# A change to a kernel

A Trainium2 kernel in raw Bass. Each change is traced through the code before it is run; then its result is given, and at the end why.

## The inputs

From the reference program:

~~~python
kernel_name = 'mk_hybrid_d1_jaxref_r8_d2a28d'
~~~

The reference program's inputs, by name, type and shape:

~~~text
L0_attn_a_x: float32 [32, 256, 128]
L0_attn_a_W_qkv: float32 [384, 128]
L0_attn_a_b_qkv: float32 [384]
L0_attn_a_W_out: float32 [128, 128]
L0_attn_a_b_out: float32 [128]
L0_attn_b_Wq: float32 [128, 128]
L0_attn_b_Wk: float32 [128, 128]
L0_attn_b_Wv: float32 [128, 128]
L0_attn_b_Wp: float32 [128, 128]
L0_attn_b_pos_emb_k: float32 [256, 8]
L0_ffn_gate_w: float32 [32, 128]
L0_ffn_gate_bias: float32 [32]
L0_ffn_w_gate: float32 [32, 64, 128]
L0_ffn_w_up: float32 [32, 64, 128]
L0_ffn_w_down: float32 [32, 128, 64]
L0_ffn_sh_gate: float32 [128, 128]
L0_ffn_sh_up: float32 [128, 128]
L0_ffn_sh_down: float32 [128, 128]
~~~

## The kernel

This version passes the check below. Parts that the changes do not touch are left out, as marked.

~~~python
import concourse.bass as bass
from concourse import mybir
from contextlib import ExitStack
BATCH, T, D = 32, 256, 128
P = 128
HALVES = T // P
H = 16
HD = D // H
TOPK = int(T * 0.3)
NE, NI = 32, 64
EB = NE * NI // P
NBLK = EB + 1
NG, GSZ = 8, NE // 8
# ... lines 14 to 16 left out
J = 16
A = T // J
HG = 8
VW = HD + 1
EPS = 1e-5
SCALE_A = float(D) ** -0.5
SCALE_B = float(HD) ** -0.5
# ... lines 24 to 26 left out
class Own:
    def __init__(self, eng, sem):
        self.eng, self.sem, self.n = eng, sem, 0
    def mark(self, ins):
        ins.then_inc(self.sem, 1)
        self.n += 1
        return self.n
    def need(self, n):
        self.eng.wait_ge(self.sem, n)
    def link(self, ins):
        self.need(self.mark(ins))
    def end(self):
        if self.n == 0:
            return
        self.need(self.n)
        self.eng.sem_clear(self.sem)
        self.n = 0
def build(nc, x, W_qkv, b_qkv, W_out, b_out, Wq, Wk, Wv, Wp, pos, gate_w, gate_bias,
# ... lines 45 to 49 left out
    AX = mybir.AxisListType.X
    ctx = ExitStack()
    with ctx:
        def sb(name, shape, dt=f32):
            return ctx.enter_context(nc.sbuf_tensor(name, shape, dt))
        def sem(name):
            return ctx.enter_context(nc.semaphore(name))
        bank = [ctx.enter_context(nc.psum_tensor(f"bank{i}", [P, 512], f32)) for i in range(8)]
        misc = bank[6:8]
        xres = sb("xres", [P, BATCH * HALVES, D])
        ident = sb("ident", [P, P])
# ... lines 61 to 67 left out
        wqT = sb("wqT", [P, D])
        wqT_a = sb("wqT_a", [P, D])
        wkT_a = sb("wkT_a", [P, D])
        wkT = sb("wkT", [P, D])
        wvbT = sb("wvbT", [P, D])
        wpT = sb("wpT", [P, D])
        px = sb("px", [P, T + (A - 1) * J])
        mask_h16 = sb("mask_h16", [P, H])
# ... lines 76 to 83 left out
        half_pow = sb("half_pow", [P, HALVES])
        eps_t = sb("eps_t", [P, HALVES])
        stats = sb("stats", [P, HALVES, 6])
        mv = sb("mv", [P, HALVES, 2])
        vareps = sb("vareps", [P, HALVES])
        rstd = sb("rstd", [P, HALVES])
        xn = sb("xn", [P, HALVES, D])
        xT = sb("xT", [P, T])
        mx = sb("mx", [P, HALVES, 8])
        mlast = sb("mlast", [P, HALVES, 8])
        nb = sb("nb", [P, 2, HALVES])
        work = sb("work", [P, HALVES, T])
        prob = sb("prob", [P, 2, HALVES, T])
        pT = sb("pT", [P, 2, HALVES, T])
        rinv = sb("rinv", [P, HALVES * H])
        onrm = sb("onrm", [P, HALVES, D])
        oT = sb("oT", [P, T])
        sctx = ctx.enter_context(ExitStack())
        def sb_setup(name, shape):
            return sctx.enter_context(nc.sbuf_tensor(name, shape, f32))
# ... lines 104 to 229 left out
        def norm_dve(dve, own, b, s):
            rows = xres[:, bass.ds(b * HALVES, HALVES), :]
# ... lines 232 to 242 left out
        def norm_pool(pool, own, b, s):
            pool.wait_ge(s["mv"], b + 1)
            own.link(pool.tensor_tensor(vareps[:, :], mv[:, :, 1], eps_t[:, :], ALU.add))
            pool.tensor_tensor(rstd[:, :], vareps[:, :], half_pow[:, :], ALU.pow).then_inc(s["rstd"], 1)
            own.end()
        def sems(tag, names):
            return {n: sem(f"{tag}_{n}") for n in names.split()}
# ... lines 250 to 257 left out
        def ab(name, shape, dt=f32):
            return actx.enter_context(nc.sbuf_tensor(name, shape, dt))
# ... lines 260 to 302 left out
        S = bank[0:3]
        PT = bank[3:5]
        O = bank[5]
        o_all = O[:, 0:HALVES * H * VW].rearrange("p (n w) -> p n w", w=VW)
        def runs(t, lag=0, n=GROUPS):
            return not isinstance(t, int) or 0 <= t - lag < n
        def wait(eng, sm, v):
            if not (isinstance(v, int) and v <= 0):
                eng.wait_ge(sm, v)
        M0, M1 = misc
        USES = ({"v": 0, "xT": -1, "oT": 2, "q0": -1, "q1": -1, "k0": -1, "k1": -1, "qn": -1},
                {"f0": 1, "n0": 2, "y": 2, "f1": 1, "n1": 1, "ktok": -1, "qtok": -1, "gram": -1, "mom": -1})
        def before(m, b, what):
            order = USES[m]
            first = sum(lag == -1 for lag in order.values())
# ... lines 318 to 326 left out
        def signs(t, what, tiles=GT):
# ... lines 328 to 351 left out
        with nc.Block() as block:
# ... lines 353 to 369 left out
                    pool.tensor_tensor(rstd[:, :], vareps[:, :], half_pow[:, :], ALU.pow).then_inc(s["rstd"], 1)
# ... lines 371 to 393 left out
            def _(pe):
# ... lines 395 to 400 left out
                def turn_x(b, n):
                    pe.wait_ge(s["xn"], b + 1)
                    use0(n)
                    for h in range(HALVES):
                        last = nc.tensor.transpose(M0[:, h * P:(h + 1) * P], xn[:, h, :], ident[:, :])
                    last.then_inc(s["m0"], 1)
                def project(m, n):
                    use0(n)
                    for j in range(2):
                        last = nc.tensor.matmul(M0[:, j * T:(j + 1) * T], wqkT[:, m // 2, 2 * (m % 2) + j, :],
                                                (xT if m < 2 else xTc)[:, :], start=True, stop=True)
                    last.then_inc(s["m0"], 1)
                def values(n):
                    use0(n)
                    for h in range(HALVES):
                        nc.tensor.matmul(M0[:, h * P:(h + 1) * P], xT[:, h * P:(h + 1) * P], wvT[:, :], start=True, stop=False)
                        last = nc.tensor.matmul(M0[:, h * P:(h + 1) * P], ones1[:, :], bv[:, :], start=False, stop=True)
                    last.then_inc(s["m0"], 1)
                def queries(n):
                    use0(n)
                    nc.tensor.matmul(M0[:, 0:T], wqT_a[:, :], xT[:, :], start=True, stop=True).then_inc(s["m0"], 1)
# ... lines 422 to 449 left out
                def scores(t, h, u):
                    g = 8 * (u % 2) + h
                    par = u // 2 % 2
                    wait(pe, s["evac"], GT * t + (-2, 0)[h] if h < 2 else GT * t + 2 * h - 4)
                    r = slice(PAD32 * (g % 4), PAD32 * (g % 4) + HD)
                    for i in range(HALVES):
                        last = nc.tensor.matmul(S[h % 3][:, i * T:(i + 1) * T], q4[r, par, g // 4, i * P:(i + 1) * P],
                                                k4[r, par, g // 4, :], start=True, stop=True)
                    last.then_inc(s["scores"], 1)
                scores(0, 0, 0)
                scores(0, 1, 0)
                def step(t, b, u):
# ... lines 462 to 467 left out
                        nc.tensor.matmul(M1[0:1, 0:GT], ones128[:, :], fail[:, :], start=True, stop=True).then_inc(s["m1"], 1)
                    def turn(h):
                        wait(pe, s["p"], 8 * (t - 2) + h + 1)
                        for i in range(HALVES):
                            for k in range(HALVES):
                                last = nc.tensor.transpose(PT[h % 2][:, k * T + i * P:k * T + (i + 1) * P],
                                                           prob[:, h % 2, i, k * P:(k + 1) * P], ident[:, :])
                        last.then_inc(s["pused"], 1)
                    def weigh(h):
# ... lines 477 to 492 left out
                    def turn_o():
                        pe.wait_ge(s["on"], t - 2)
                        use0(m0_before(bb, "oT"))
                        for i in range(HALVES):
                            last = nc.tensor.transpose(M0[:, i * P:(i + 1) * P], onrm[:, i, :], ident[:, :])
                        last.then_inc(s["m0"], 1)
                    def project_o():
                        wait(pe, s["m0c"], m0_before(bb, "oT") + 1)
                        use1(m1_before(bb, "y"))
                        for i in range(HALVES):
                            nc.tensor.matmul(M1[:, i * P:(i + 1) * P], oT[:, i * P:(i + 1) * P], woT[:, :], start=True, stop=False)
                            last = nc.tensor.matmul(M1[:, i * P:(i + 1) * P], ones1[:, :], bo[:, :], start=False, stop=True)
                        last.then_inc(s["m1"], 1)
# ... lines 506 to 533 left out
                    if even and front:
                        wait(pe, s["m0c"], m0_before(bb, "k1") + 1)
# ... lines 536 to 547 left out
            def _(act):
                own = Own(act, s["aown"])
                act.wait_ge(s["inid"], 32)
                def take_x(n):
                    wait(act, s["m0"], n + 1)
                    own.link(nc.scalar.activation(xT[:, :], M0[:, 0:T], ACT.Copy, accum_out=xsum[:, 0:1]))
                    own.link(nc.scalar.mul(xsum[:, 1:2], xsum[:, 0:1], -1.0 / T))
                    nc.scalar.activation(xTc[:, :], xT[:, :], ACT.Identity, bias=xsum[:, 1:2]).then_inc(s["m0c"], 1)
                def take_q(m, par, n):
                    wait(act, s["m0"], n + 1)
# ... lines 558 to 563 left out
                    last.then_inc(s["m0c"], 1)
                def take_v(slot, n):
                    wait(act, s["m0"], n + 1)
                    nc.scalar.copy(vaug4[:, slot, :, :, 0:HD].rearrange("p t h d -> p (t h) d"),
                                   M0[:, 0:T].rearrange("p (n d) -> p n d", d=HD)).then_inc(s["m0c"], 1)
                def take_qn(n):
                    wait(act, s["m0"], n + 1)
                    nc.scalar.activation(qnat[:, :], M0[:, 0:T], ACT.Identity, bias=bnat[:, 0:1]).then_inc(s["m0c"], 1)
# ... lines 572 to 576 left out
                def exponentials(t, h, u):
# ... lines 578 to 582 left out
                    last.then_inc(s["exp"], 1)
                def step(t, b, u):
# ... lines 585 to 594 left out
                    if runs(t, 3):
                        wait(act, s["pv"], 8 * (t - 2))
                        nc.scalar.copy(osum[:, :, :].rearrange("p c i -> p (c i)"), O[:, :]).then_inc(s["oc"], 1)
                    def copy_pt(h):
                        wait(act, s["pused"], 8 * (t - 2) + h + 1)
                        wait(act, s["pv"], 8 * (t - 2) + h - 1)
                        nc.scalar.copy(pT[:, h % 2, :, :].rearrange("p t i -> p (t i)"), PT[h % 2][:, :]).then_inc(s["pt"], 1)
# ... lines 602 to 605 left out
                    for h in range(9):
# ... lines 607 to 624 left out
                        if even and h == 3 and runs(bb, 2, BATCH):
                            wait(act, s["m0"], m0_before(bb, "oT") + 1)
                            nc.scalar.copy(oT[:, :], M0[:, 0:T]).then_inc(s["m0c"], 1)
# ... lines 628 to 636 left out
            def _(dve):
# ... lines 638 to 642 left out
                dve.wait_ge(s["ini"], 3)
                def statistics(b):
                    for h in range(HALVES):
                        n = own.mark(V.bn_stats(stats[:, h, :], xrow(b, h)))
                    own.need(n)
                    for h in range(HALVES):
                        n = V.bn_aggr(mv[:, h, :], stats[:, h, :])
                    n.then_inc(s["mv"], 1)
                def xrow(b, h):
                    if isinstance(b, int):
                        return xres[:, b * HALVES + h, :]
                    return xres[:, bass.ds(b * HALVES + h, 1), :].rearrange("p a d -> p (a d)")
                def normed(b):
                    dve.wait_ge(s["rstd"], b + 1)
                    for h in range(HALVES):
                        n = V.tensor_scalar(xn[:, h, :], xrow(b, h), mv[:, h, 0:1], rstd[:, h:h + 1], ALU.subtract, ALU.mult)
                    n.then_inc(s["xn"], 1)
                def take_k(n):
                    wait(dve, s["m1"], n + 1)
                    V.tensor_copy(ktok[:, :, :].rearrange("p i d -> p (i d)"), M1[:, 0:T]).then_inc(s["m1c"], 1)
                def take_qr(n):
                    wait(dve, s["m1"], n + 1)
                    V.tensor_copy(qtok[:, :, :].rearrange("p i d -> p (i d)"), M1[:, 0:T]).then_inc(s["m1c"], 1)
                def take_g(n):
                    wait(dve, s["m1"], n + 1)
                    V.tensor_tensor(gram[:, :], M1[:, 0:P], mask_bd[:, :, :].rearrange("p h d -> p (h d)"), ALU.mult).then_inc(s["m1c"], 1)
                def take_mom(b, n):
                    wait(dve, s["m1"], n + 1)
                    wait(dve, s["m1c"], n - 1)
                    V.tensor_tensor(prod[:, :, :].rearrange("p n d -> p (n d)"), M1[:, 0:T], qtok[:, :, :].rearrange("p i d -> p (i d)"),
                                    ALU.mult).then_inc(s["m1c"], 1)
                    wait(dve, s["m1c"], n + 1)
                    own.link(V.tensor_reduce(var[:, :], prod[:, :, :], AX, ALU.add))
                    V.tensor_scalar(var[:, :], var[:, :], 0.0, None, ALU.max).then_inc(s["var"], 1)
                def guess(b, par):
# ... lines 678 to 680 left out
                    dve.sem_inc(s["u0"], 2)
# ... lines 682 to 688 left out
                def step(t, b, u):
# ... lines 690 to 695 left out
                    def evac(h):
                        if not runs(t, -1):
                            return
                        wait(dve, s["scores"], 8 * (t + 1) + h + 1)
# ... lines 700 to 706 left out
                    def judge():
                        V.tensor_scalar(fail[:, :], fine[:, z2, :], -1.0, 1.0, ALU.mult, ALU.add).then_inc(s["failed"], 1)
# ... lines 709 to 726 left out
                    def move(k, done, prev, out):
                        if runs(t):
# ... lines 729 to 732 left out
                            V.tensor_tensor(out, prev, tmp[:, :], ALU.add).then_inc(s[done], 1)
                    def normalise():
                        n1 = m1_before(bb, "n0" if even else "n1")
                        wait(dve, s["m1"], n1 + 1)
# ... lines 737 to 739 left out
                        V.tensor_tensor(onrm[:, :, :].rearrange("p i (h d) -> p i h d", d=HD)[:, :, q:q + 8, :], sums[:, :, :, 0:HD],
                                        rinv8[:, :, :].unsqueeze(3).to_broadcast([P, HALVES, 8, HD]), ALU.mult).then_inc(s["m1c"], 1)
                        wait(dve, s["m1c"], n1 + 1)
                        dve.sem_inc(s["on"], 1)
                    def check_flags():
                        n1 = m1_before(bb, "f0" if even else "f1")
                        wait(dve, s["m1"], n1 + 1)
                        V.tensor_copy(flags[:, 0:GT], M1[0:1, 0:GT]).then_inc(s["m1c"], 1)
                        wait(dve, s["m1c"], n1 + 1)
                        own.link(V.tensor_reduce(flags[:, GT:GT + 1], flags[:, 0:GT], AX, ALU.max))
                        redo(dve, V, z2)
                        dve.sem_inc(s["okay"], 1)
                    def probabilities(h):
                        if not runs(t, 2):
                            return
                        wait(dve, s["exp"], 8 * (t - 2) + h + 1)
                        wait(dve, s["pused"], 8 * (t - 2) + h - 1)
# ... lines 757 to 765 left out
                    for h in range(8):
# ... lines 767 to 793 left out
                        if h == 6 and even and tail:
                            wait(dve, s["m1"], m1_before(bb, "y") + 1)
                            for i in range(HALVES):
                                n = V.tensor_tensor(xrow(bb - 2, i), xrow(bb - 2, i), M1[:, i * P:(i + 1) * P], ALU.add)
                            n.then_inc(s["m1c"], 1)
# ... lines 799 to 814 left out
                    if u == 3:
                        dve.sem_inc(s["gate"], 1)
# ... lines 817 to 852 left out
        m1 = sb("m1", [P, HALVES * NG])
# ... lines 854 to 861 left out
        def xrow(b, h):
            if isinstance(b, int):
                return xres[:, b * HALVES + h, :]
            return xres[:, bass.ds(b * HALVES + h, 1), :].rearrange("p a d -> p (a d)")
        def wait(eng, sm, v):
            if not (isinstance(v, int) and v <= 0):
                eng.wait_ge(sm, v)
        def experts(tag):
            s = sems(tag, "mv rstd xn m mc gu th gm hid lg comb yused own pown gate")
# ... lines 871 to 873 left out
            SLOT = {"p1": 0, "p2": 1, "p3": 3, "xT": 4, "p4": 5, "rt": 6, "p5": 7, "p6": 9, "p7": 11, "cT": 15, "p0": 16}
            AHEAD = ("xT", "rt", "cT", "p0")
            def use(b, what):
                order = [w for w in SLOT if not (isinstance(b, int) and b == BATCH - 1 and w in AHEAD)]
                return 4 + len(SLOT) * b + order.index(what)
# ... lines 879 to 891 left out
            with nc.Block() as block:
                @block.gpsimd
                def _(pool):
                    own = Own(pool, s["pown"])
                    def deviation(b):
                        pool.wait_ge(s["mv"], b + 1)
                        own.link(pool.tensor_tensor(vareps[:, :], mv[:, :, 1], eps_t[:, :], ALU.add))
                        pool.tensor_tensor(rstd[:, :], vareps[:, :], half_pow[:, :], ALU.pow).then_inc(s["rstd"], 1)
                    deviation(0)
                    own.end()
                    def batch(b, par, more):
                        for e in range(EB):
                            pool.wait_ge(s["mc"], 4 + len(SLOT) * b if e < 2 else use(b, f"p{e // 2}") + 1)
                            wait(pool, s["lg"], NBLK * b + e - 3 if e >= NBUF else NBLK * b + e - 4)
                            pool.wait_ge(s["gm"], products(b, e) + 1)
                            pool.tensor_tensor(hid[:, e % NBUF, :], g_m[:, e % NBUF, :],
                                               cbs[:, e // 2 % NBUF, e % 2 * T:(e % 2 + 1) * T], ALU.mult).then_inc(s["hid"], 1)
                            if e == 1 and more:
                                deviation(b + 1)
                    all_batches(pool, batch, own.end)
                @block.tensor
                def _(pe):
# ... lines 914 to 918 left out
                    def turn_x(b, n):
                        pe.wait_ge(s["xn"], b + 1)
                        wait(pe, s["mc"], n)
                        for h in range(HALVES):
                            last = nc.tensor.transpose(M[:, h * P:(h + 1) * P], xn[:, h, :], ident[:, :])
                        last.then_inc(s["m"], 1)
# ... lines 925 to 941 left out
                    def down(b, e, par):
                        if e == 0:
                            wait(pe, s["yused"], b - 1)
# ... lines 945 to 959 left out
                    def batch(b, par, more):
# ... lines 961 to 986 left out
                def _(act):
# ... lines 988 to 990 left out
                    def take(b, par, w, n):
# ... lines 992 to 1009 left out
                    def batch(b, par, more):
# ... lines 1011 to 1025 left out
                def _(dve):
# ... lines 1027 to 1029 left out
                    def statistics(b):
                        dve.sem_inc(s["gate"], 1)
                        for h in range(HALVES):
                            n = own.mark(V.bn_stats(stats[:, h, :], xrow(b, h)))
                        own.need(n)
                        for h in range(HALVES):
                            n = V.bn_aggr(mv[:, h, :], stats[:, h, :])
                        n.then_inc(s["mv"], 1)
                    def normed(b):
                        dve.wait_ge(s["rstd"], b + 1)
                        for h in range(HALVES):
                            n = V.tensor_scalar(xn[:, h, :], xrow(b, h), mv[:, h, 0:1], rstd[:, h:h + 1], ALU.subtract, ALU.mult)
                        n.then_inc(s["xn"], 1)
                    def router(b, n_rt):
# ... lines 1044 to 1052 left out
                        return [
# ... lines 1054 to 1061 left out
                            lambda: [V.tensor_tensor(gsc[:, :, 0:NG], m1[:, :].rearrange("p (h g) -> p h g", h=HALVES),
                                                     m2[:, :].rearrange("p (h g) -> p h g", h=HALVES), ALU.add)],
# ... lines 1064 to 1067 left out
                            lambda: [V.tensor_tensor(by_group, by_group, gm[:, :, :].unsqueeze(3).to_broadcast([P, HALVES, NG, GSZ]), ALU.mult)],
                            lambda: [V.tensor_scalar(sc_[:, :, :], sc_[:, :, :], 0.0, None, ALU.add)],
# ... lines 1070 to 1072 left out
                            lambda: [V.tensor_scalar(wsum[:, :], wsum[:, :], 1e-20, None, ALU.add)],
                            lambda: [V.reciprocal(wsum[:, :], wsum[:, :])],
                            lambda: [V.tensor_scalar(comb[:, h, :], comb[:, h, :], wsum[:, h:h + 1], 0.5 * ROUTED_SCALE, ALU.mult, ALU.mult) for h in H2],
                            lambda: [V.tensor_copy(pieces[:, :, 0, :], comb[:, :, :])],
                            lambda: [V.tensor_tensor(rest[:, :, :], comb[:, :, :], pieces[:, :, 0, :], ALU.subtract)],
                            lambda: [V.tensor_copy(pieces[:, :, 1, :], rest[:, :, :])],
                            lambda: [V.tensor_tensor(pieces[:, :, 2, :], rest[:, :, :], pieces[:, :, 1, :], ALU.subtract)],
                        ]
                    def run(f):
                        if own.n:
                            own.need(own.n)
                        for i in f():
                            own.mark(i)
                    def done():
                        own.need(own.n)
                        dve.sem_inc(s["comb"], 1)
                    statistics(0)
                    normed(0)
                    for f in router(0, 1):
                        run(f)
                    done()
                    own.end()
                    FIRST, EACH = 8, 4
                    def add_y(b, par):
                        dve.wait_ge(s["lg"], NBLK * (b + 1))
                        for h in range(HALVES):
                            n = V.tensor_tensor(xrow(b, h), xrow(b, h), Y[par][h][:, 0:D], ALU.add)
                        n.then_inc(s["yused"], 1)
                    def batch(b, par, more):
                        steps = router(b + 1, use(b, "rt")) if more else []
                        at = 0
                        for e in range(NBLK):
                            def some(k):
                                nonlocal at
                                if e >= FIRST:
                                    for _ in range(k):
                                        if at < len(steps):
                                            run(steps[at])
                                            at += 1
                            some(1)
                            g = GU[e % 3]
                            dve.wait_ge(s["th"], products(b, e) + 1)
                            wait(dve, s["gm"], products(b, e) - 1)
                            n = own.mark(V.scalar_tensor_tensor(g_s[:, e % 3, :], th[:, e % 3, :], 1.0, g[:, 0:T], ALU.add, ALU.mult))
                            some(1)
                            own.need(n)
                            if e < EB:
                                wait(dve, s["hid"], EB * b + e - 3)
                            else:
                                wait(dve, s["lg"], NBLK * b)
                            V.tensor_tensor(g_m[:, e % NBUF if e < EB else NBUF, :], g_s[:, e % 3, :], g[:, T:2 * T], ALU.mult).then_inc(s["gm"], 1)
                            some(EACH - 2)
                            if more and e == 0:
                                statistics(b + 1)
                            if more and e == 3:
                                normed(b + 1)
                            if at == len(steps) and at:
                                done()
                                steps, at = [], 0
                            if e == 2 and not (isinstance(b, int) and b == 0):
                                add_y(b - 1, 1 - par)
                    all_batches(dve, batch, own.end)
# ... lines 1135 to 1291 stand in the diff
            @block.sync
            def _(sp):
                for c in range(4):
                    n = BATCH * HALVES // 4
                    sp.dma_start(out_dram[:, c * n:(c + 1) * n, :], xres[:, c * n:(c + 1) * n, :]).then_inc(s_out, 16)
                sp.wait_ge(s_out, 16 * 4)
_INS = ['L0_attn_a_x', 'L0_attn_a_W_qkv', 'L0_attn_a_b_qkv', 'L0_attn_a_W_out', 'L0_attn_a_b_out',
        'L0_attn_b_Wq', 'L0_attn_b_Wk', 'L0_attn_b_Wv', 'L0_attn_b_Wp', 'L0_attn_b_pos_emb_k',
        'L0_ffn_gate_w', 'L0_ffn_gate_bias', 'L0_ffn_w_gate', 'L0_ffn_w_up', 'L0_ffn_w_down',
        'L0_ffn_sh_gate', 'L0_ffn_sh_up', 'L0_ffn_sh_down']
def kernel(**inputs):
    import numpy as _np
    import concourse.bacc as _bacc
    from concourse import mybir as _mybir
    from concourse.bass_utils import run_bass_kernel_spmd as _run
    nc = _bacc.Bacc("TRN2", target_bir_lowering=False, num_devices=1)
    arrays, args = {}, []
    for name in _INS:
        a = _np.ascontiguousarray(inputs[name])
        arrays[f"in_{name}_dram"] = a
        args.append(nc.dram_tensor(f"in_{name}_dram", a.shape, _mybir.dt.from_np(a.dtype), kind="ExternalInput").ap())
    args.append(nc.dram_tensor("out_0_dram", (BATCH, T, D), _mybir.dt.float32, kind="ExternalOutput").ap())
    build(nc, *args)
    r = _run(nc, [arrays], core_ids=[0])
    return r.results[0]["out_0_dram"]
~~~

## The check

Each version is built for the chip and then run in the instruction-level simulator with its race detector on. The run must end, and the outputs must be finite and agree with the reference within bounds. A version can fail by a data race, a semaphore race, a deadlock, NaN or inf, wrong values, a read of memory that it has not written, or a refusal by the build. The simulator fills memory that was never written with NaN and refuses most reads of bytes that still belong to an earlier tile. The race detector takes semaphore waits and drains, with what follows from them, as order. Queue order serves between TensorE's matmuls and transposes, except in the row-tile case below; on another engine it does not order a compute instruction's write after an earlier compute instruction's read, whatever the distance. It also counts as data races, when nothing orders them, two engines on one PSUM bank and 32-partition quadrant, reads included; two matmuls from different row tiles of one tiling mode into one bank and quadrant; and two Pool instructions in which different Q7 cores both read or both write the same 16 partitions, the cores being counted from each operand's start partition. A wait on an engine's compute instruction covers its earlier compute instructions. Most reads of SBUF or PSUM bytes last written under another tensor's name are refused, padding included.

## Change 1, to the kernel above

~~~diff
--- before.py
+++ after.py
@@ -1135,157 +1135,281 @@
                     add_y(BATCH - 1, 1)
                     dve.wait_ge(s["yused"], BATCH)
         experts("f1")
-        wqrep = sb("wqrep", [P, H, P])
-        vaug = sb("vaug", [P, HALVES, H, VW])
-        q1 = sb("q1", [P, A, HG, J])
-        q2 = sb("q2", [P, A, H, J])
-        qTb = sb("qTb", [P, T])
-        kTb = sb("kTb", [P, T])
-        pTb = sb("pTb", [P, 2, HALVES, HG, P])
-        mxb = sb("mxb", [P, 2, HALVES])
-        s = sems("b", "mv rstd xn tr cp yused q1 rep q2 scores nmax sdve sact pused pt pv on y own pown gate2 vini")
+        bctx = ctx.enter_context(ExitStack())
+        def bb_(name, shape):
+            return bctx.enter_context(nc.sbuf_tensor(name, shape, f32))
+        wqrep = bb_("wqrep", [P, H, P])
+        vaug = bb_("vaug", [P, 2, HALVES, H, VW])
+        q1 = bb_("q1", [P, 2, A, HG, J])
+        q2 = bb_("q2", [P, A, H, J])
+        xTb = bb_("xTb", [P, T])
+        qTb = bb_("qTb", [P, T])
+        kTb = bb_("kTb", [P, 2, T])
+        pTb = bb_("pTb", [P, 2, HALVES, HG, P])
+        mxb = bb_("mxb", [P, 2, HALVES])
+        s = sems("b", "mv rstd xn m0 m0c m1 m1c q1 scores smax nmax exp pused pt pv on yused ini own pown gate")
         PAIRS = H
+        S = bank[0:2]
+        PT = bank[2:4]
+        O = bank[4]
+        M0, M1 = bank[5], bank[6]
+        o_all = O[:, 0:HALVES * H * VW].rearrange("p (n w) -> p n w", w=VW)
+        SLOT0 = {"xT'": 5, "qk'": 6, "oT": 6, "v'": 7}
+        SLOT1 = {"r5": 0, "r6": 2, "r7": 4, "y": 7, "r0'": 8, "r1'": 9, "r2'": 10, "r3'": 12, "r4'": 14}
+        FIRST0, FIRST1 = 3, 5
+        def use(slots, first, b, what):
+            static = isinstance(b, int)
+            order = [w for w in slots if not (static and (b == 0 and w in ("oT", "y") or b == BATCH - 1 and w[-1] == "'"))]
+            return first + len(slots) * b - (0 if static and b == 0 else 1) + order.index(what)
+        def batches(eng, batch, end):
+            batch(0, 0, False, True)
+            end()
+            with eng.Fori(0, BATCH // 2 - 1) as i:
+                for v in range(2):
+                    batch(i * 2 + (1 + v), (1 + v) % 2, True, True)
+                    end()
+            batch(BATCH - 1, 1, True, False)
+            end()
+        LAST0 = use(SLOT0, FIRST0, BATCH - 1, "oT") + 1
+        LAST1 = use(SLOT1, FIRST1, BATCH - 1, "y") + 1
         with nc.Block() as block:
             @block.gpsimd
             def _(pool):
                 own = Own(pool, s["pown"])
-                with pool.Fori(0, BATCH) as b:
-                    norm_pool(pool, own, b, s)
+                def deviation(b):
+                    pool.wait_ge(s["mv"], b + 1)
+                    own.link(pool.tensor_tensor(vareps[:, :], mv[:, :, 1], eps_t[:, :], ALU.add))
+                    pool.tensor_tensor(rstd[:, :], vareps[:, :], half_pow[:, :], ALU.pow).then_inc(s["rstd"], 1)
+                    own.end()
+                deviation(0)
+                with pool.Fori(0, BATCH - 1) as b:
+                    deviation(b + 1)
             @block.tensor
             def _(pe):
-                pe.sem_inc(s["pv"], 2)
-                pe.sem_inc(s["pused"], 2)
-                with pe.Fori(0, BATCH) as b:
+                def turn_x(b, n):
                     pe.wait_ge(s["xn"], b + 1)
+                    wait(pe, s["m0c"], n)
                     for h in range(HALVES):
-                        last = nc.tensor.transpose(misc[0][:, h * P:(h + 1) * P], xn[:, h, :], ident[:, :])
-                    last.then_inc(s["tr"], 1)
-                    pe.wait_ge(s["yused"], b + 1)
-                    pe.wait_ge(s["cp"], 4 * b + 1)
-                    nc.tensor.matmul(misc[1][:, 0:T], wqT[:, :], xT[:, :], start=True, stop=True)
-                    nc.tensor.matmul(misc[1][:, T:2 * T], wkT[:, :], xT[:, :], start=True, stop=True).then_inc(s["tr"], 1)
+                        last = nc.tensor.transpose(M0[:, h * P:(h + 1) * P], xn[:, h, :], ident[:, :])
+                    last.then_inc(s["m0"], 1)
+                def project(n):
+                    wait(pe, s["m0c"], n)
+                    nc.tensor.matmul(M0[:, 0:T], wqT[:, :], xTb[:, :], start=True, stop=True)
+                    nc.tensor.matmul(M0[:, T:2 * T], wkT[:, :], xTb[:, :], start=True, stop=True).then_inc(s["m0"], 1)
+                def values(n):
+                    wait(pe, s["m0c"], n)
                     for h in range(HALVES):
-                        last = nc.tensor.matmul(misc[0][:, h * P:(h + 1) * P], xT[:, h * P:(h + 1) * P], wvbT[:, :], start=True, stop=True)
-                    last.then_inc(s["tr"], 1)
-                    for r in range(H // 2):
-                        if r >= 2:
-                            pe.wait_ge(s["q2"], H // 2 * b + r - 1)
+                        last = nc.tensor.matmul(M0[:, h * P:(h + 1) * P], xTb[:, h * P:(h + 1) * P], wvbT[:, :], start=True, stop=True)
+                    last.then_inc(s["m0"], 1)
+                def repeat(r, n):
+                    wait(pe, s["m1c"], n)
+                    for i in range(2):
+                        last = nc.tensor.matmul(M1[:, i * T:(i + 1) * T], wqrep[:, 2 * r + i, :], xTb[:, :], start=True, stop=True)
+                    last.then_inc(s["m1"], 1)
+                def scores(b, u, par):
+                    wait(pe, s["exp"], PAIRS * b + u - 1)
+                    hg = u // 8
+                    for i in range(2):
+                        a = 8 * ((u // 4) % 2) + 2 * (u % 4) + i
+                        o = S[u % 2][:, i * T:(i + 1) * T]
+                        r = slice(64 * hg, 64 * hg + 64)
+                        nc.tensor.matmul(o, q1[r, par, a, :, :], kTb[r, par, :], start=True, stop=False)
+                        last = nc.tensor.matmul(o, q2[:, a, hg * HG:(hg + 1) * HG, :], px[:, (A - 1 - a) * J:(A - 1 - a) * J + T],
+                                                start=False, stop=True)
+                    last.then_inc(s["scores"], 1)
+                def turn(b, u):
+                    pe.wait_ge(s["exp"], PAIRS * b + u + 1)
+                    wait(pe, s["pt"], PAIRS * b + u - 1)
+                    for t in range(HALVES):
                         for i in range(2):
-                            last = nc.tensor.matmul(PT[r % 2][:, i * T:(i + 1) * T], wqrep[:, 2 * r + i, :], xT[:, :], start=True, stop=True)
-                        last.then_inc(s["rep"], 1)
-                    pe.wait_ge(s["q2"], H // 2 * b + H // 2)
-                    pe.wait_ge(s["q1"], b + 1)
-                    pe.wait_ge(s["cp"], 4 * b + 3)
-                    def scores(u):
-                        pe.wait_ge(s["sdve"], PAIRS * b + u + 1)
-                        pe.wait_ge(s["sact"], PAIRS * b + u + 1)
-                        hg = u // 8
-                        for i in range(2):
-                            a = 8 * ((u // 4) % 2) + 2 * (u % 4) + i
-                            o = S[u % 3][:, i * T:(i + 1) * T]
-                            r = slice(64 * hg, 64 * hg + 64)
-                            nc.tensor.matmul(o, q1[r, a, :, :], kTb[r, :], start=True, stop=False)
-                            last = nc.tensor.matmul(o, q2[:, a, hg * HG:(hg + 1) * HG, :], px[:, (A - 1 - a) * J:(A - 1 - a) * J + T],
-                                                    start=False, stop=True)
-                        last.then_inc(s["scores"], 1)
-                    def weigh(g):
+                            o = PT[u % 2][:, t * T:(t + 1) * T].rearrange("p (h i j) -> p h i j", h=HG, i=2)[:, :, i, :]
+                            last = nc.tensor.transpose(o, prob[:, u % 2, i, t * P:(t + 1) * P], ident[:, :])
+                    last.then_inc(s["pused"], 1)
+                def weigh(b, par, g, j):
+                    if j == 0:
                         pe.wait_ge(s["pt"], PAIRS * b + 4 * g + 4)
-                        hg, i = g // 2, g % 2
-                        for h in range(HG):
-                            for t in range(HALVES):
-                                o = (i * H + hg * HG + h) * VW
-                                last = nc.tensor.matmul(O[:, o:o + VW], pTb[:, g % 2, t, h, :], vaug[:, t, hg * HG + h, :],
-                                                        start=(t == 0), stop=(t == HALVES - 1))
+                    if g == 0 and j == 0:
+                        wait(pe, s["on"], b)
+                    hg, i = g // 2, g % 2
+                    for h in (2 * j, 2 * j + 1):
+                        for t in range(HALVES):
+                            o = (i * H + hg * HG + h) * VW
+                            last = nc.tensor.matmul(O[:, o:o + VW], pTb[:, g % 2, t, h, :], vaug[:, par, t, hg * HG + h, :],
+                                                    start=(t == 0), stop=(t == HALVES - 1))
+                    if j == 3:
                         last.then_inc(s["pv"], 1)
-                    for u in range(3):
-                        scores(u)
+                def turn_o(b, n):
+                    pe.wait_ge(s["on"], b + 1)
+                    wait(pe, s["m0c"], n)
+                    for i in range(HALVES):
+                        last = nc.tensor.transpose(M0[:, i * P:(i + 1) * P], onrm[:, i, :], ident[:, :])
+                    last.then_inc(s["m0"], 1)
+                def project_o(n0, n1):
+                    pe.wait_ge(s["m0c"], n0)
+                    wait(pe, s["m1c"], n1)
+                    for i in range(HALVES):
+                        last = nc.tensor.matmul(M1[:, i * P:(i + 1) * P], oT[:, i * P:(i + 1) * P], wpT[:, :], start=True, stop=True)
+                    last.then_inc(s["m1"], 1)
+                turn_x(0, 0)
+                project(1)
+                values(2)
+                pe.wait_ge(s["ini"], 2)
+                for r in range(5):
+                    repeat(r, r)
+                pe.wait_ge(s["m1c"], 4)
+                pe.wait_ge(s["q1"], 1)
+                pe.wait_ge(s["m0c"], 3)
+                scores(0, 0, 0)
+                scores(0, 1, 0)
+                def batch(b, par, prev, more):
                     for u in range(PAIRS):
-                        pe.wait_ge(s["sact"], PAIRS * b + u + 4)
-                        if u >= 2:
-                            pe.wait_ge(s["pt"], PAIRS * b + u - 1)
-                        for t in range(HALVES):
-                            for i in range(2):
-                                o = PT[u % 2][:, t * T:(t + 1) * T].rearrange("p (h i j) -> p h i j", h=HG, i=2)[:, :, i, :]
-                                last = nc.tensor.transpose(o,
-                                                           prob[:, u % 2, i, t * P:(t + 1) * P], ident[:, :])
-                        last.then_inc(s["pused"], 1)
-                        if u + 3 < PAIRS:
-                            scores(u + 3)
-                        if u % 4 == 1 and u > 4:
-                            weigh(u // 4 - 1)
-                    weigh(3)
-                    pe.wait_ge(s["on"], b + 1)
-                    for i in range(HALVES):
-                        last = nc.tensor.transpose(misc[0][:, i * P:(i + 1) * P], onrm[:, i, :], ident[:, :])
-                    last.then_inc(s["tr"], 1)
-                    pe.wait_ge(s["cp"], 4 * b + 4)
-                    for i in range(HALVES):
-                        last = nc.tensor.matmul(misc[1][:, i * P:(i + 1) * P], oT[:, i * P:(i + 1) * P], wpT[:, :], start=True, stop=True)
-                    last.then_inc(s["y"], 1)
+                        g, j = (u - 5) // 4, (u - 5) % 4
+                        if u >= 5:
+                            weigh(b, par, g, j)
+                        elif u >= 1 and prev:
+                            weigh(b - 1, 1 - par, 3, u - 1)
+                        for w in [w for w, at in SLOT0.items() if at == u]:
+                            if w == "oT" and prev:
+                                turn_o(b - 1, use(SLOT0, FIRST0, b, w))
+                            elif w[-1] == "'" and more:
+                                n = use(SLOT0, FIRST0, b, w)
+                                {"xT'": lambda: turn_x(b + 1, n), "qk'": lambda: project(n), "v'": lambda: values(n)}[w]()
+                        for w in [w for w, at in SLOT1.items() if at == u]:
+                            if w == "y":
+                                if prev:
+                                    project_o(use(SLOT0, FIRST0, b, "oT") + 1, use(SLOT1, FIRST1, b, w))
+                            elif more or w[-1] != "'":
+                                repeat(int(w[1]), use(SLOT1, FIRST1, b, w))
+                        turn(b, u)
+                        if u == PAIRS // 2 - 2:
+                            pe.wait_ge(s["m1c"], use(SLOT1, FIRST1, b, "r7") + 1)
+                        if u == PAIRS - 2 and more:
+                            pe.wait_ge(s["m1c"], use(SLOT1, FIRST1, b, "r3'") + 1)
+                            pe.wait_ge(s["q1"], b + 2)
+                            pe.wait_ge(s["m0c"], use(SLOT0, FIRST0, b, "v'") + 1)
+                        if u + 2 < PAIRS:
+                            scores(b, u + 2, par)
+                        elif more:
+                            scores(b + 1, u + 2 - PAIRS, 1 - par)
+                batches(pe, batch, lambda: None)
+                for j in range(4):
+                    weigh(BATCH - 1, 1, 3, j)
+                turn_o(BATCH - 1, LAST0)
+                project_o(LAST0 + 1, LAST1)
             @block.scalar
             def _(act):
-                act.sem_inc(s["sact"], 3)
-                act.wait_ge(s["vini"], 1)
-                with act.Fori(0, BATCH) as b:
-                    act.wait_ge(s["tr"], 4 * b + 1)
-                    nc.scalar.copy(xT[:, :], misc[0][:, 0:T]).then_inc(s["cp"], 1)
-                    act.wait_ge(s["tr"], 4 * b + 2)
-                    nc.scalar.copy(qTb[:, :], misc[1][:, 0:T])
-                    nc.scalar.copy(kTb[:, :], misc[1][:, T:2 * T]).then_inc(s["cp"], 1)
-                    act.wait_ge(s["tr"], 4 * b + 3)
-                    nc.scalar.copy(vaug[:, :, :, 0:HD].rearrange("p t h d -> p (t h) d"),
-                                   misc[0][:, 0:T].rearrange("p (n d) -> p n d", d=HD)).then_inc(s["cp"], 1)
+                def take(par, w, n):
+                    act.wait_ge(s["m0"], n + 1)
+                    if w == "xT'":
+                        i = nc.scalar.copy(xTb[:, :], M0[:, 0:T])
+                    elif w == "qk'":
+                        nc.scalar.copy(kTb[:, par, :], M0[:, T:2 * T])
+                        i = nc.scalar.copy(qTb[:, :], M0[:, 0:T])
+                    elif w == "v'":
+                        i = nc.scalar.copy(vaug[:, par, :, :, 0:HD].rearrange("p t h d -> p (t h) d"),
+                                           M0[:, 0:T].rearrange("p (n d) -> p n d", d=HD))
+                    else:
+                        i = nc.scalar.copy(oT[:, :], M0[:, 0:T])
+                    i.then_inc(s["m0c"], 1)
+                act.wait_ge(s["ini"], 1)
+                take(0, "xT'", 0)
+                take(0, "qk'", 1)
+                take(0, "v'", 2)
+                def batch(b, par, prev, more):
                     for u in range(PAIRS):
                         act.wait_ge(s["nmax"], PAIRS * b + u + 1)
-                        act.wait_ge(s["pused"], PAIRS * b + u + 1)
+                        wait(act, s["pused"], PAIRS * b + u - 1)
                         for i in range(2):
-                            last = nc.scalar.activation(prob[:, u % 2, i, :], S[u % 3][:, i * T:(i + 1) * T], ACT.Exp,
+                            last = nc.scalar.activation(prob[:, u % 2, i, :], S[u % 2][:, i * T:(i + 1) * T], ACT.Exp,
                                                         bias=nb[:, u % 2, i:i + 1], scale=SCALE_B)
-                        last.then_inc(s["sact"], 1)
-                    act.wait_ge(s["tr"], 4 * b + 4)
-                    nc.scalar.copy(oT[:, :], misc[0][:, 0:T]).then_inc(s["cp"], 1)
+                        last.then_inc(s["exp"], 1)
+                        for w in [w for w, at in SLOT0.items() if at == u]:
+                            if prev if w == "oT" else more:
+                                take(1 - par, w, use(SLOT0, FIRST0, b, w))
+                batches(act, batch, lambda: None)
+                take(0, "oT", LAST0)
             @block.vector
             def _(dve):
                 own = Own(dve, s["own"])
                 V = nc.vector
-                V.memset(vaug[:, :, :, :], 1.0).then_inc(s["vini"], 1)
+                V.memset(vaug[:, :, :, :, :], 1.0).then_inc(s["ini"], 1)
                 V.tensor_copy(wqrep[:, :, :].rearrange("p h (j d) -> p h j d", d=HD),
-                              wqT[:, :].rearrange("p (h d) -> p h d", d=HD).unsqueeze(2).to_broadcast([P, H, J, HD])).then_inc(s["yused"], 1)
-                dve.sem_inc(s["sdve"], 3)
-                with dve.Fori(0, BATCH) as b:
-                    norm_dve(dve, own, b, s)
-                    for r in range(H // 2):
-                        dve.wait_ge(s["rep"], H // 2 * b + r + 1)
-                        V.tensor_tensor(q2[:, :, 2 * r:2 * r + 2, :].rearrange("p a h j -> p h a j"),
-                                        PT[r % 2][:, :].rearrange("p (h a j) -> p h a j", h=2, a=A),
-                                        mask_h16[:, :].unsqueeze(1).unsqueeze(1).to_broadcast([P, 2, A, J]), ALU.mult).then_inc(s["q2"], 1)
-                    dve.wait_ge(s["cp"], 4 * b + 2)
-                    V.tensor_tensor(q1[:, :, :, :], qTb[:, :].rearrange("p (a j) -> p a j", j=J).unsqueeze(2).to_broadcast([P, A, HG, J]),
+                              wqT[:, :].rearrange("p (h d) -> p h d", d=HD).unsqueeze(2).to_broadcast([P, H, J, HD])).then_inc(s["ini"], 1)
+                def statistics(b):
+                    dve.sem_inc(s["gate"], 1)
+                    for h in range(HALVES):
+                        n = own.mark(V.bn_stats(stats[:, h, :], xrow(b, h)))
+                    own.need(n)
+                    for h in range(HALVES):
+                        n = V.bn_aggr(mv[:, h, :], stats[:, h, :])
+                    n.then_inc(s["mv"], 1)
+                def normed(b):
+                    dve.wait_ge(s["rstd"], b + 1)
+                    for h in range(HALVES):
+                        n = V.tensor_scalar(xn[:, h, :], xrow(b, h), mv[:, h, 0:1], rstd[:, h:h + 1], ALU.subtract, ALU.mult)
+                    n.then_inc(s["xn"], 1)
+                def mask(r, n):
+                    dve.wait_ge(s["m1"], n + 1)
+                    V.tensor_tensor(q2[:, :, 2 * r:2 * r + 2, :].rearrange("p a h j -> p h a j"),
+                                    M1[:, :].rearrange("p (h a j) -> p h a j", h=2, a=A),
+                                    mask_h16[:, :].unsqueeze(1).unsqueeze(1).to_broadcast([P, 2, A, J]), ALU.mult).then_inc(s["m1c"], 1)
+                def by_head(par, n):
+                    dve.wait_ge(s["m0c"], n + 1)
+                    V.tensor_tensor(q1[:, par, :, :, :], qTb[:, :].rearrange("p (a j) -> p a j", j=J).unsqueeze(2).to_broadcast([P, A, HG, J]),
                                     mask_h8[:, :].unsqueeze(1).unsqueeze(3).to_broadcast([P, A, HG, J]), ALU.mult).then_inc(s["q1"], 1)
-                    def copy_pt(u):
-                        dve.wait_ge(s["pused"], PAIRS * b + u + 3)
-                        if u % 4 == 0:
-                            dve.wait_ge(s["pv"], 4 * b + u // 4 + 1)
-                        V.tensor_copy(pTb[:, (u // 4) % 2, :, :, 2 * J * (u % 4):2 * J * (u % 4 + 1)],
-                                      PT[u % 2][:, :].rearrange("p (t h r) -> p t h r", t=2, h=HG)).then_inc(s["pt"], 1)
-                    for u in range(PAIRS):
-                        dve.wait_ge(s["scores"], PAIRS * b + u + 1)
-                        V.tensor_reduce(mxb[:, u % 2, :], S[u % 3][:, :].rearrange("p (i t) -> p i t", i=2), AX, ALU.max).then_inc(s["sdve"], 1)
-                        dve.wait_ge(s["sdve"], PAIRS * b + u + 4)
-                        V.tensor_scalar(nb[:, u % 2, :], mxb[:, u % 2, :], -SCALE_B, None, ALU.mult).then_inc(s["nmax"], 1)
-                        if u >= 1:
-                            copy_pt(u - 1)
-                    copy_pt(PAIRS - 1)
-                    dve.wait_ge(s["pv"], 4 * b + 6)
+                def copy_pt(b, u, g, v):
+                    dve.wait_ge(s["pused"], PAIRS * b + u + 1)
+                    if v == 0:
+                        wait(dve, s["pv"], 4 * b + g - 1)
+                    V.tensor_copy(pTb[:, g % 2, :, :, 2 * J * v:2 * J * (v + 1)],
+                                  PT[u % 2][:, :].rearrange("p (t h r) -> p t h r", t=2, h=HG)).then_inc(s["pt"], 1)
+                def normalise(b):
+                    dve.wait_ge(s["pv"], 4 * b + 4)
                     own.link(V.reciprocal(rinv[:, :], o_all[:, :, HD]))
                     V.tensor_tensor(onrm[:, :, :].rearrange("p i (h d) -> p (i h) d", d=HD), o_all[:, :, 0:HD],
                                     rinv[:, :].unsqueeze(2).to_broadcast([P, HALVES * H, HD]), ALU.mult).then_inc(s["on"], 1)
-                    dve.wait_ge(s["y"], b + 1)
-                    rows = xres[:, bass.ds(b * HALVES, HALVES), :]
-                    V.tensor_tensor(rows, rows, misc[1][:, 0:T].rearrange("p (i d) -> p i d", i=HALVES), ALU.add).then_inc(s["yused"], 1)
-                    dve.wait_ge(s["yused"], b + 2)
-                    dve.sem_inc(s["gate2"], 1)
-                    own.end()
+                def add_y(b, n):
+                    dve.wait_ge(s["m1"], n + 1)
+                    for h in range(HALVES):
+                        i = V.tensor_tensor(xrow(b, h), xrow(b, h), M1[:, h * P:(h + 1) * P], ALU.add)
+                    i.then_inc(s["m1c"], 1)
+                statistics(0)
+                normed(0)
+                by_head(0, 1)
+                for r in range(5):
+                    mask(r, r)
+                own.end()
+                def batch(b, par, prev, more):
+                    for u in range(PAIRS):
+                        dve.wait_ge(s["scores"], PAIRS * b + u + 1)
+                        V.tensor_reduce(mxb[:, u % 2, :], S[u % 2][:, :].rearrange("p (i t) -> p i t", i=2), AX, ALU.max).then_inc(s["smax"], 1)
+                        dve.wait_ge(s["smax"], PAIRS * b + u + 1)
+                        V.tensor_scalar(nb[:, u % 2, :], mxb[:, u % 2, :], -SCALE_B, None, ALU.mult).then_inc(s["nmax"], 1)
+                        if u >= 1:
+                            copy_pt(b, u - 1, (u - 1) // 4, (u - 1) % 4)
+                        elif prev:
+                            copy_pt(b - 1, PAIRS - 1, 3, 3)
+                        if u == 0 and more:
+                            statistics(b + 1)
+                        if u == 2 and more:
+                            normed(b + 1)
+                        if u == 5 and prev:
+                            normalise(b - 1)
+                        if u == 7 and more:
+                            by_head(1 - par, use(SLOT0, FIRST0, b, "qk'"))
+                        for w in [w for w, at in SLOT1.items() if at == u]:
+                            if w == "y":
+                                if prev:
+                                    add_y(b - 1, use(SLOT1, FIRST1, b, w))
+                            elif more or w[-1] != "'":
+                                mask(int(w[1]), use(SLOT1, FIRST1, b, w))
+                batches(dve, batch, own.end)
+                copy_pt(BATCH - 1, PAIRS - 1, 3, 3)
+                normalise(BATCH - 1)
+                add_y(BATCH - 1, LAST1)
+                dve.wait_ge(s["m1c"], LAST1 + 1)
+                own.end()
+        bctx.close()
         experts("f2")
         s_out = sem("s_out")
         with nc.Block() as block:
~~~

### Trace

**1. The hunks, in order.**
- Allocations: `bctx`, closed before `experts("f2")`. `vaug`, `q1` and `kTb` gain a parity axis; `xTb` is new. `S`=bank 0–1, `PT`=2–3, `O`=4, `M0`=5, `M1`=6. The semaphore list changes.
- `SLOT0`, `SLOT1`, `use`, `batches`, `LAST0`, `LAST1`: shared numbering for `m0`/`m0c` and `m1`/`m1c`.
- Pool: `deviation`, on `mv`, `rstd`, `vareps`.
- PE: prelude, then `batch` with scores two ahead, `turn`, `weigh` in quarters (`j`), next-batch projections, `turn_o`, `project_o`.
- ACT: `take` from `M0`, and the exponentials.
- DVE: `mask`, `by_head`, `copy_pt`, `normalise`, `add_y`.

**2. Numbering.** Do PE, ACT and DVE agree on `use`? For `M1`, the prelude uses 0–4. Batch 0 omits `y`, so `r5`=5 up to `r4'`=12. Batch 1 starts at 5+9−1=13. Batch 31 has `r5`=283 and `y`=286, so `LAST1`=287. For `M0`, the prelude uses 0–2, batch 0 uses 3–5, batch 1 starts at 3+4−1=6, batch 31 has `oT`=126, and `LAST0`=127. Loop values of `b` are not ints and keep every slot; they run 1..30 with parity 1,0. The counts agree.

**3. Score banks.** Is `S[u % 2]` rewritten too early? `wait(pe, s["exp"], PAIRS * b + u - 1)` means pairs up to u−2 have been exponentiated. ACT reads after `nmax`, which follows the reduce through `smax`, so DVE and ACT are never on the bank together. That is the separation the Trainium skill's PSUM page asks for, by bank and quadrant. `nb` and `mxb` reuse is ordered by the same chain. For `prob`, `pused` ≥ 16b+u−1 means turns up to u−2 are complete. Closed.

**4. `q2`, a single copy.** Scores 0–7 read heads 0–7 (r0–r3), and scores 8–15 read heads 8–15 (r4–r7). `r0'` runs at u=8, while `scores(b,7)` was issued at PE u=5. `r4'` runs at u=14, while `scores(b,15)` was issued at u=13. `mask` waits `m1`, incremented by a later PE instruction, which covers those reads. In the other direction, PE at u=6 waits for `r7`, and at u=14 for `r3'`. Batch 0 waits `m1c` ≥ 4. Closed.

**5. `xTb`, `qTb`, `kTb`, `q1`, `vaug`.** `xTb` is last read for batch b by `r7` at u=4. `take` of `xT'` waits for `turn_x` at u=5, later on PE. `qTb` is rewritten a batch later, after PE passed `pe.wait_ge(s["q1"], b + 2)`. `kTb` and `q1` alternate by parity, and their old readers precede the PE work that is waited on. `vaug[:, 1 - par]` is rewritten at u=7, after the group-3 `weigh` calls at u=1..4. Its ones column comes from the memset; ACT waits `ini` 1 and PE waits `ini` 2. Closed.

**6. Statistics.** `statistics(b + 1)` overwrites `mv`, which `normed(b)` read. The `scores` wait ahead of it follows `turn_x(b)`, which waited `xn`. `vareps` reuse is ordered through `rstd`, `normed` and the next `mv`. Each `own.end()` waits before clearing. Closed.

**7. Do the quarters of `weigh` cover all four groups?** The lines are `g, j = (u - 5) // 4, (u - 5) % 4` and `if u >= 5: weigh(b, par, g, j)`, with `u` in `range(PAIRS)`, 0..15.
- u=5..8: g=0, j=0..3, `pv` incremented at u=8.
- u=9..12: g=1, j=0..3, `pv` incremented at u=12.
- u=13, 14, 15: g=2, j=0, 1, 2. j=3 would need u=16, which does not exist.

The next batch runs `weigh(b - 1, 1 - par, 3, u - 1)` at u=1..4, which is group 3 only, and nothing at u=0. Hence group 2 with j=3 is never issued. Its increment, under `if j == 3: last.then_inc(s["pv"], 1)`, never occurs either. Each batch gives 3 increments of `pv`, not 4.

**8. What waits on `pv` see.** In `copy_pt`, when v=0: `wait(dve, s["pv"], 4 * b + g - 1)`.
- Batch 0: g=0 and g=1 need −1 and 0, which are skipped. g=2 at DVE u=9 needs 1, present from PE u=8. g=3 at u=13 needs 2, present from PE u=12. Batch 0 passes.
- Batch 1, DVE u=0: `copy_pt(b - 1, 15, 3, 3)` has v=3, so there is no `pv` wait.
- Batch 1, DVE u=1: `copy_pt(b, 0, 0, 0)` needs `pv` ≥ 4+0−1 = 3. The value is 2.

**9. Can `pv` reach 3 later?** The next increment is `weigh(0, 0, 3, 3)` at PE u=4 of batch 1. Before it, PE at u=2 runs `turn(b, 2)`, which waits `exp` ≥ 16+3 = 19. ACT's third exponential of the batch waits `nmax` ≥ 19. DVE gives that increment in its u=2 iteration, behind the blocked `copy_pt`. At u=1, DVE had already given `nmax` 18, so PE does pass u=1. The cycle is DVE on `pv`, PE on `exp`, ACT on `nmax`, then DVE again. No other increment of `pv` is printed, and the old priming `pe.sem_inc(s["pv"], 2)` is removed. The hang holds on every schedule.

**10. Other `pv` users.** `normalise(b)` waits `pv` ≥ 4b+4; for batch 0 that is 4, but only 3 increments would ever exist by then. The skipped matmuls would also leave heads 14 and 15 of one half of `O` unwritten. Both come after the first stop.

**11. Remaining places.** `M0` passes PE to ACT and `M1` passes PE to DVE, each gated by `m0c`/`m1c`, so no two engines share a bank. `PT` reuse waits `pt` ≥ 16b+u−1. `weigh` at g=0 waits `on` ≥ b. The second close of `bctx` at the outer exit finds an empty stack. The growth is about 11 KiB per partition; the total cannot be formed from the printed lines.

**12. Weighing.** No race, unwritten read or illegal operand was found on the path through batch 0. The missing fourth quarter of group 2 is certain. The forecast is a hang early in batch 1, with DVE waiting for `pv` 3 while it holds 2.

Verdict before the run: it deadlocks (chance of passing: 3 in 100).

### Result

The version deadlocked.

~~~text
DeadlockException: Deadlock detected!
simulate(): machine quiescent with 8 timeline(s) still parked — deadlock:
  Core 0: PE waits for ACT, ACT waits for DVE, DVE waits for PE.
  The program has branches, so an instruction said to be still to come may never run.
  Core 0: PE is stuck at I-22845 (EventSemaphore, just before kernel.py:1226): b_exp (Sem170) is 18 and must be >= 19. ACT I-23884 (Activation, kernel.py:1323) adds 1 on each pass of its loop, and ACT is stuck in that loop at I-23894; 47 more instructions would add to it.
  Core 0: ACT is stuck at I-23894 (EventSemaphore, just before kernel.py:1323): b_nmax (Sem169) is 18 and must be >= 19. DVE I-24353 (TensorScalarPtr, kernel.py:1387) adds 1 on each pass of its loop, and DVE is stuck in that loop at I-24402; 47 more instructions would add to it.
  Core 0: DVE is stuck at I-24402 (TensorCopy, kernel.py:1364): b_pv (Sem173) is 2 and must be >= 3. PE I-22875 (Matmult, kernel.py:1237) would add 1, but comes 26 instructions after I-22845, where PE is stuck; 9 more instructions would add to it.
  Core 0: PL is stuck at I-22475 (TensorTensor, kernel.py:1181): b_mv (Sem159) is 3 and must be >= 4. DVE I-24383 (BNStatsAggregate, kernel.py:1344) adds 1 on each pass of its loop, and DVE is stuck in that loop at I-24402; 1 more instruction would add to it.
  Core 0: SP is stuck at I-24964 (EventSemaphore): barrier_Pool_Activation_PE_DVE_SP_release (Sem97) is 0 and m
~~~

## Trying a fix

Steps 7 to 9 found this fault. The message repeats their cycle: DVE at I-24402 holds `b_pv` 2 and needs 3, PE at I-22845 needs `b_exp` 19, ACT at I-23894 needs `b_nmax` 19. Group 2 lacks its quarter j=3. Issuing it at u=15, beside j=2, needs no wait and leaves the tail after `batches` unchanged.

~~~diff
--- before.py
+++ after.py
@@ -1267,4 +1267,6 @@
                         if u >= 5:
                             weigh(b, par, g, j)
+                            if u == PAIRS - 1:
+                                weigh(b, par, g, j + 1)
                         elif u >= 1 and prev:
                             weigh(b - 1, 1 - par, 3, u - 1)
~~~

At u=15 the values are g=2 and j=2, so the added call writes heads 14 and 15 of that half and raises `pv` to 4b+3, which the next batch's first `copy_pt` needs. Group 3 then brings 4b+4 for `normalise`. The call adds no wait and no memory. What remains is a fault that the early stop hid, in the loop batches, the last batch or `experts("f2")`; the recount of slots and waits shows none. Chance of passing: 88 in 100.

The patched version passed the check.

The run confirms that the missing quarter was the fault; the patched version was not run on a chip. The patch cures it: the matmuls of heads 14 and 15 are issued as well as the increment. It gives up the even spread, with two quarters at u=15 and none at the next u=0, where the call could also stand, given one more after `batches`. "the next batch's first `copy_pt`" is false: that is `copy_pt(b - 1, PAIRS - 1, 3, 3)`, without a `pv` wait; the u=1 call needs 4b+3.

## Why change 1 failed

The rule is from the code: a wait passes only when its count is reached, and the `pv` waits count 4 increments a batch: fewer leave a wait unmet, and more would let it pass early. Before the change, `weigh` ran whole for groups 0 to 2 at u=5, 9 and 13, and `weigh(3)` followed the loop, four increments in each batch. A chip would hang too; the Trainium skill's debugging page lists an unsatisfiable set of semaphore waits among the usual causes of hangs.

The trace in hindsight. The trace's forecast was right. Steps 7, 8 and 9 decided it, and they hold.

The second consequence in step 10, the unwritten part of `O` and the shortfall at `normalise`, has the same origin and is absent from the patched version. That version's pass, in the simulator, also supports the closings of steps 2 to 6 and 11 as far as the check goes. The space total in step 11 rested on left-out allocations.

To carry over. When a loop's work is split into quarters and shifted by an offset across iterations, list every (group, quarter) pair up to the last trip and into the next one. Then compare the semaphore increments per batch with the factor used in the waits.
